# A change to a kernel

A Trainium2 kernel in Tile. Each change is traced through the code before it is run; then its result is given, and at the end why.

## The inputs

From the reference program:

~~~python
kernel_name = 'mk_macaron_d2_jaxref_r8_bc55f7'
~~~

The reference program's inputs, by name, type and shape:

~~~text
L0_attn_x: float32 [8, 512, 128]
L0_attn_Wq: float32 [1024, 128]
L0_attn_Wk: float32 [1024, 128]
L0_attn_Wv: float32 [1024, 128]
L0_attn_Wo: float32 [128, 1024]
L0_attn_bo: float32 [128]
L0_ffn_w_gate: float32 [352, 128]
L0_ffn_w_up: float32 [352, 128]
L0_ffn_w_down: float32 [128, 352]
L1_attn_w_qkv: float32 [6, 128, 384]
L1_attn_w_out: float32 [6, 128, 128]
L1_attn_b_out: float32 [6, 128]
L1_attn_gamma: float32 [6, 128]
L1_attn_beta: float32 [6, 128]
L1_ffn_Wg: float32 [8, 128]
L1_ffn_W1: float32 [8, 256, 128]
L1_ffn_W2: float32 [8, 256, 128]
L1_ffn_W3: float32 [8, 128, 256]
~~~

## The kernel

This version passes the check below.

~~~python
from contextlib import ExitStack
import concourse.bass as bass
from concourse import mybir
from concourse._compat import with_exitstack
from concourse.masks import make_identity
F32 = mybir.dt.float32
I32 = mybir.dt.int32
AF = mybir.ActivationFunctionType
ALU = mybir.AluOpType
AX = mybir.AxisListType
PSUM = bass.MemoryType.PSUM
P = 128
D = 128
NB = 8
TT = 512
NC = TT // P
GT = 4
HEADS, DH = 16, 64
NPAIR = HEADS // 2
FI = 352
FK = [(0, 128), (128, 128), (256, 96)]
BLOCK = 16
E = 8
HID = 256
DEPTH = 6
EPS = 1e-5
EXP_BITS = 0x7F800000
MAGIC = 1.5 * 2.0**22
TOWARD_ZERO = 1.0 - 2.0**-23
@with_exitstack
def macaron_kernel(
    ctx: ExitStack,
    tc,
    x_in: bass.AP,
    wqT: bass.AP,
    wkT: bass.AP,
    wvT: bass.AP,
    woT: bass.AP,
    bo: bass.AP,
    w_gate: bass.AP,
    w_up: bass.AP,
    w_down: bass.AP,
    w_qkv: bass.AP,
    w_vT: bass.AP,
    w_out: bass.AP,
    b_out: bass.AP,
    gammaT: bass.AP,
    betaT: bass.AP,
    wgT: bass.AP,
    w1T: bass.AP,
    w2T: bass.AP,
    w3T: bass.AP,
    out: bass.AP,
):
    nc = tc.nc
    const = ctx.enter_context(tc.tile_pool(name="const", bufs=1))
    stat = ctx.enter_context(tc.tile_pool(name="stat", bufs=2))
    norm = ctx.enter_context(tc.tile_pool(name="norm", bufs=3))
    route = ctx.enter_context(tc.tile_pool(name="route", bufs=2))
    misc = ctx.enter_context(tc.tile_pool(name="misc", bufs=1, space=PSUM))
    ident = const.tile([P, P], F32, name="ident")
    make_identity(nc, ident)
    eps = const.tile([P, 1], F32, name="eps")
    nc.vector.memset(eps, EPS)
    idx8 = const.tile([P, E], F32, name="idx8")
    for e in range(E):
        nc.vector.memset(idx8[:, e : e + 1], float(e - E))
    xs = []
    for t in range(NB):
        xt = const.tile([P, NC, D], F32, name=f"x{t}", tag=f"x{t}")
        xs.append(xt)
    def load_x(t):
        nc.sync.dma_start(xs[t], x_in[t].rearrange("(c p) d -> p c d", p=P))
    load_x(0)
    NW = 3 * P + 3 * P + FI
    wraw = const.tile([P, NW], F32, name="wraw")
    nc.vector.memset(wraw[:, 2 * P : 3 * P], 0.0)
    nc.vector.memset(wraw[:, 5 * P : 6 * P], 0.0)
    for i, w in enumerate((w_gate, w_up)):
        for r, (k0, kn) in enumerate(FK):
            col = (3 * i + r) * P
            nc.scalar.dma_start(wraw[:kn, col : col + P], w[k0 : k0 + kn, :])
    nc.scalar.dma_start(wraw[:, 6 * P :], w_down)
    for t in range(1, NB):
        load_x(t)
    def load(name, shape, src, engine):
        w = const.tile(shape, F32, name=name, tag=name)
        engine.dma_start(w, src)
        return w
    wq_sb = load("wq_sb", [P, HEADS * DH], wqT, nc.sync)
    wk_sb = load("wk_sb", [P, HEADS * DH], wkT, nc.sync)
    wv_sb = load("wv_sb", [P, HEADS * DH], wvT, nc.sync)
    wo_sb = load("wo_sb", [P, NPAIR, D], woT.rearrange("(k p) m -> p k m", p=P), nc.sync)
    bo_sb = load("bo_sb", [P, D], bo.partition_broadcast(P), nc.sync)
    wg_sb = load("wg_sb", [P, E], wgT, nc.sync)
    w1_sb = load("w1_sb", [P, E, HID], w1T, nc.sync)
    w2_sb = load("w2_sb", [P, E, HID], w2T, nc.sync)
    w3_sb = load(
        "w3_sb", [P, E, HID // P, D], w3T.rearrange("e (k p) d -> p e k d", p=P), nc.sync
    )
    wqkv_sb = load("wqkv_sb", [P, DEPTH, 2 * D], w_qkv[:, :, : 2 * D].rearrange("l d c -> d l c"), nc.sync)
    wvT_sb = load("wvT_sb", [P, DEPTH, D], w_vT.rearrange("l d c -> d l c"), nc.sync)
    wout_sb = load("wout_sb", [P, DEPTH, D], w_out.rearrange("l d c -> d l c"), nc.sync)
    bout_sb = load("bout_sb", [P, DEPTH, D], b_out.partition_broadcast(P), nc.sync)
    gamma_sb = load("gamma_sb", [P, DEPTH], gammaT, nc.sync)
    beta_sb = load("beta_sb", [P, DEPTH], betaT, nc.sync)
    def ln_stats(tiles):
        n = len(tiles) * NC
        st = stat.tile([P, n, 6], F32, name="st", tag="st")
        mv = stat.tile([P, n, 2], F32, name="mv", tag="mv", bufs=3)
        for i, xt in enumerate(tiles):
            for c in range(NC):
                nc.vector.bn_stats(st[:, i * NC + c, :], xt[:, c, :])
        for i in range(n):
            nc.vector.bn_aggr(mv[:, i, :], st[:, i, :])
        sd = stat.tile([P, n], F32, name="sd", tag="sd")
        nc.scalar.activation(sd, mv[:, :, 1], AF.Sqrt, bias=eps)
        rstd = stat.tile([P, n], F32, name="rstd", tag="rstd", bufs=3)
        nc.vector.reciprocal(rstd, sd)
        return mv, rstd
    def ln_apply(dst, xt, stats, i):
        mv, rstd = stats
        for c in range(NC):
            k = i * NC + c
            nc.vector.tensor_scalar(
                dst[:, c, :], xt[:, c, :], mv[:, k, 0:1], rstd[:, k : k + 1],
                ALU.subtract, ALU.mult,
            )
    def transpose4(src, name):
        ps = misc.tile([P, TT], F32, name=name, tag="misc")
        for c in range(NC):
            nc.tensor.transpose(ps[:, c * P : (c + 1) * P], src[:, c, :], ident)
        return ps
    def ln_transposed(dst, xt, stats, i):
        xh = norm.tile([P, NC, D], F32, name="xh", tag="xh")
        ln_apply(xh, xt, stats, i)
        ps = transpose4(xh, "xhT")
        nc.scalar.copy(dst, ps)
    def quantize(pool, src, tag, n):
        nb = n // BLOCK
        bc = [P, nb, BLOCK]
        def blocks(t):
            return t.rearrange("p (n k) -> p n k", k=BLOCK)
        sc = pool.tile([P, nb], F32, name=f"{tag}_sc", tag=f"{tag}_sc")
        nc.vector.tensor_reduce(sc, blocks(src), AX.X, ALU.max, apply_absolute_value=True)
        nc.vector.tensor_scalar(sc, sc, 1.0 / 6.0, 1e-12, ALU.mult, ALU.max)
        rs = pool.tile([P, nb], F32, name=f"{tag}_rs", tag=f"{tag}_rs")
        nc.vector.reciprocal(rs, sc)
        xn = pool.tile([P, n], F32, name=f"{tag}_xn", tag=f"{tag}_xn")
        nc.vector.tensor_tensor(blocks(xn), blocks(src), rs[:, :, None].to_broadcast(bc), ALU.mult)
        mg = pool.tile([P, n], F32, name=f"{tag}_mg", tag=f"{tag}_mg")
        nc.vector.tensor_scalar(
            mg.bitcast(I32), xn.bitcast(I32), EXP_BITS, None, ALU.bitwise_and
        )
        nc.vector.tensor_scalar(mg, mg, 1.0, MAGIC, ALU.max, ALU.mult)
        nc.vector.scalar_tensor_tensor(xn, xn, TOWARD_ZERO, mg, ALU.mult, ALU.add)
        nc.vector.tensor_tensor(xn, xn, mg, ALU.subtract)
        xq = pool.tile([P, n], F32, name=f"{tag}_xq", tag=f"{tag}_xq")
        nc.gpsimd.tensor_tensor(blocks(xq), blocks(xn), sc[:, :, None].to_broadcast(bc), ALU.mult)
        return xq
    wgu = const.tile([P, 2, FI], F32, name="wgu")
    wdn = const.tile([P, 3, D], F32, name="wdn")
    with tc.tile_pool(name="wq4", bufs=1) as wpool:
        wq4 = quantize(wpool, wraw, "w4", NW)
        for i in range(2):
            ps = misc.tile([P, TT], F32, name="wT", tag="misc")
            for r, (k0, kn) in enumerate(FK):
                col = (3 * i + r) * P
                nc.tensor.transpose(
                    ps[:, k0 : k0 + kn], wq4[:kn, col : col + P], ident[:kn, :kn]
                )
            nc.scalar.copy(wgu[:, i, :], ps[:, :FI])
        ps = misc.tile([P, TT], F32, name="wdT", tag="misc")
        for r, (k0, kn) in enumerate(FK):
            nc.tensor.transpose(
                ps[:kn, r * D : (r + 1) * D], wq4[:, 6 * P + k0 : 6 * P + k0 + kn], ident
            )
        nc.scalar.copy(wdn[:, 0:2, :].rearrange("p r d -> p (r d)"), ps[:, : 2 * D])
        nc.scalar.copy(wdn[:96, 2, :], ps[:96, 2 * D : 3 * D])
    def ffn4(ph):
        with tc.tile_pool(name=f"f{ph}_sb", bufs=2) as sb, tc.tile_pool(
            name=f"f{ph}_gu", bufs=2, space=PSUM
        ) as ps_gu, tc.tile_pool(name=f"f{ph}_t", bufs=3, space=PSUM) as ps_t:
            stats = {}
            def hidden(t):
                if t % GT == 0:
                    stats[t // GT] = ln_stats(xs[t : t + GT])
                xh = norm.tile([P, NC, D], F32, name="xh", tag="xh")
                ln_apply(xh, xs[t], stats[t // GT], t % GT)
                xq = quantize(sb, xh.rearrange("p c d -> p (c d)"), "x4", NC * D)
                pst = ps_t.tile([P, TT], F32, name="xqT_ps", tag="t")
                for c in range(NC):
                    nc.tensor.transpose(
                        pst[:, c * P : (c + 1) * P], xq[:, c * D : (c + 1) * D], ident
                    )
                xqT = sb.tile([P, TT], F32, name="xqT", tag="xqT")
                nc.scalar.copy(xqT, pst)
                h = sb.tile([P, NC, FI], F32, name="h", tag="h")
                for c in range(NC):
                    pg = ps_gu.tile([P, FI], F32, name="pg", tag="pg")
                    pu = ps_gu.tile([P, FI], F32, name="pu", tag="pu")
                    lhsT = xqT[:, c * P : (c + 1) * P]
                    nc.tensor.matmul(pg, lhsT, wgu[:, 0, :], start=True, stop=True)
                    nc.tensor.matmul(pu, lhsT, wgu[:, 1, :], start=True, stop=True)
                    sg = sb.tile([P, FI], F32, name="sg", tag="sg")
                    nc.scalar.activation(sg, pg, AF.Silu)
                    nc.vector.tensor_tensor(h[:, c, :], sg, pu, ALU.mult)
                return h
            def down(t, h):
                hq = quantize(sb, h.rearrange("p c f -> p (c f)"), "h4", NC * FI)
                hqT = sb.tile([P, 3, TT], F32, name="hqT", tag="hqT")
                for r, (k0, kn) in enumerate(FK):
                    pst = ps_t.tile([P, TT], F32, name="hqT_ps", tag="t")
                    for c in range(NC):
                        nc.tensor.transpose(
                            pst[:kn, c * P : (c + 1) * P],
                            hq[:, c * FI + k0 : c * FI + k0 + kn],
                            ident,
                        )
                    nc.scalar.copy(hqT[:kn, r, :], pst[:kn, :])
                py = ps_t.tile([P, NC, D], F32, name="py", tag="t")
                for c in range(NC):
                    for r, (k0, kn) in enumerate(FK):
                        nc.tensor.matmul(
                            py[:, c, :],
                            hqT[:kn, r, c * P : (c + 1) * P],
                            wdn[:kn, r, :],
                            start=(r == 0),
                            stop=(r == 2),
                        )
                nc.vector.scalar_tensor_tensor(xs[t], py, 0.5, xs[t], ALU.mult, ALU.add)
            h = hidden(0)
            for t in range(NB):
                ahead = hidden(t + 1) if t + 1 < NB else None
                down(t, h)
                h = ahead
    def attention():
        scale = DH**-0.5
        with tc.tile_pool(name="a_sb", bufs=2) as sb, tc.tile_pool(
            name="a_sc", bufs=2, space=PSUM
        ) as ps_s, tc.tile_pool(name="a_pt", bufs=2, space=PSUM) as ps_p, tc.tile_pool(
            name="a_o", bufs=1, space=PSUM
        ) as ps_o:
            stats, hTs, oTs = {}, {}, {}
            qTs, kTs, vs, pos, sums = {}, {}, {}, {}, {}
            probs, probsT = {}, {}
            NPT = NB * NPAIR
            def prepare(b):
                if b % GT == 0:
                    stats[b // GT] = ln_stats(xs[b : b + GT])
                hTs[b] = sb.tile([P, TT], F32, name="hT", tag="hT")
                ln_transposed(hTs[b], xs[b], stats[b // GT], b % GT)
                nc.gpsimd.tensor_tensor(
                    xs[b], xs[b], bo_sb[:, None, :].to_broadcast([P, NC, D]), ALU.add
                )
                oTs[b] = sb.tile([P, NPAIR, TT], F32, name="oT", tag="oT")
            def cols(g):
                return slice(g % NPAIR * P, (g % NPAIR + 1) * P)
            def project_q(g):
                ps = misc.tile([P, TT], F32, name="pq", tag="misc")
                nc.tensor.matmul(ps, wq_sb[:, cols(g)], hTs[g // NPAIR], start=True, stop=True)
                qTs[g] = sb.tile([P, TT], F32, name="qT", tag="qT")
                nc.scalar.mul(qTs[g], ps, scale)
            def project_k(g):
                ps = misc.tile([P, TT], F32, name="pk", tag="misc")
                nc.tensor.matmul(ps, wk_sb[:, cols(g)], hTs[g // NPAIR], start=True, stop=True)
                kTs[g] = sb.tile([P, TT], F32, name="kT", tag="kT")
                nc.scalar.copy(kTs[g], ps)
            def project_v(g):
                ps = misc.tile([P, NC, P], F32, name="pv", tag="misc")
                hT = hTs[g // NPAIR]
                for c in range(NC):
                    nc.tensor.matmul(
                        ps[:, c, :], hT[:, c * P : (c + 1) * P], wv_sb[:, cols(g)],
                        start=True, stop=True,
                    )
                vs[g] = sb.tile([P, NC, P], F32, name="v", tag="v")
                nc.scalar.copy(vs[g], ps)
            def scores(g, c):
                if c == 0:
                    sums[g] = sb.tile([P, NC * 2], F32, name="sums", tag="sums")
                ps = ps_s.tile([P, 2, TT], F32, name="pS", tag="pS")
                for j in range(2):
                    rows = slice(j * DH, (j + 1) * DH)
                    nc.tensor.matmul(
                        ps[:, j, :], qTs[g][rows, c * P : (c + 1) * P], kTs[g][rows, :],
                        start=True, stop=True,
                    )
                probs[g, c] = ps
            def softmax(g, c):
                ps = probs[g, c]
                nmax = sb.tile([P, 2], F32, name="nmax", tag="nmax", bufs=4)
                nc.vector.tensor_reduce(nmax, ps, AX.X, ALU.max, negate=True)
                pe = sb.tile([P, 2, TT], F32, name="pe", tag="pe", bufs=3)
                for j in range(2):
                    nc.scalar.activation(
                        pe[:, j, :], ps[:, j, :], AF.Exp, bias=nmax[:, j : j + 1],
                        accum_out=sums[g][:, 2 * c + j : 2 * c + j + 1],
                    )
                probs[g, c] = pe
            def transposes(g, c):
                if c == 0:
                    probsT[g] = sb.tile([P, 2, NC, TT], F32, name="aT", tag="aT")
                pe = probs.pop((g, c))
                for j in range(2):
                    ps = ps_p.tile([P, NC, P], F32, name="pT", tag="pT")
                    for k in range(NC):
                        nc.tensor.transpose(ps[:, k, :], pe[:, j, k * P : (k + 1) * P], ident)
                    dst = probsT[g][:, j, :, c * P : (c + 1) * P]
                    if j == 1 and c == 3:
                        nc.scalar.copy(dst, ps)
                    else:
                        nc.vector.tensor_copy(dst, ps)
            def times_v(g, ks):
                if ks[0] == 0:
                    pos[g] = ps_o.tile([P, TT], F32, name="po", tag="po")
                for k in ks:
                    for j in range(2):
                        rows = slice(j * DH, (j + 1) * DH)
                        nc.tensor.matmul(
                            pos[g][rows, :], vs[g][:, k, rows], probsT[g][:, j, k, :],
                            start=(k == 0), stop=(k == NC - 1),
                        )
            def finish(g):
                b, pr = divmod(g, NPAIR)
                del probsT[g]
                rsum = sb.tile([P, NC * 2], F32, name="rsum", tag="rsum")
                nc.vector.tensor_scalar(rsum, sums.pop(g), 1e-10, None, ALU.add)
                nc.vector.reciprocal(rsum, rsum)
                wide = sb.tile([P, NC, P], F32, name="wide", tag="wide", bufs=1)
                nc.gpsimd.tensor_copy(
                    wide.rearrange("p c (j d) -> p (c j) d", d=DH),
                    rsum[:, :, None].to_broadcast([P, NC * 2, DH]),
                )
                ps = transpose4(wide, "pr")
                r = sb.tile([P, TT], F32, name="r", tag="r", bufs=1)
                nc.scalar.copy(r, ps)
                nc.vector.tensor_tensor(oTs[b][:, pr, :], pos.pop(g), r, ALU.mult)
                if pr < NPAIR - 1:
                    return
                py = misc.tile([P, NC, D], F32, name="py", tag="misc")
                for c in range(NC):
                    for k in range(NPAIR):
                        nc.tensor.matmul(
                            py[:, c, :], oTs[b][:, k, c * P : (c + 1) * P], wo_sb[:, k, :],
                            start=(k == 0), stop=(k == NPAIR - 1),
                        )
                nc.vector.tensor_tensor(xs[b], py, xs[b], ALU.add)
            prepare(0)
            project_q(0)
            project_k(0)
            project_v(0)
            pe_order = ExitStack()
            pe_order.enter_context(tc.manual_schedule(engines={mybir.EngineType.PE}))
            for g in range(NPT + 1):
                new, old = g < NPT, g > 0
                nxt = g + 1 < NPT
                if new:
                    scores(g, 0)
                    scores(g, 1)
                    softmax(g, 0)
                    softmax(g, 1)
                if old:
                    transposes(g - 1, 2)
                    transposes(g - 1, 3)
                if new and g % NPAIR == NPAIR - 2 and g // NPAIR + 1 < NB:
                    prepare(g // NPAIR + 1)
                if nxt:
                    project_q(g + 1)
                if old:
                    times_v(g - 1, (0, 1))
                if new:
                    scores(g, 2)
                    scores(g, 3)
                    softmax(g, 2)
                    softmax(g, 3)
                if nxt:
                    project_k(g + 1)
                if new:
                    transposes(g, 0)
                    transposes(g, 1)
                if old:
                    times_v(g - 1, (2, 3))
                if nxt:
                    project_v(g + 1)
                if old:
                    finish(g - 1)
            pe_order.close()
    def first_max(G, n, m, oh):
        bc = [P, n, E]
        idx = idx8[:, None, :].to_broadcast(bc)
        nc.vector.tensor_reduce(m, G, AX.X, ALU.max)
        nc.vector.tensor_tensor(oh, G, m[:, :, None].to_broadcast(bc), ALU.is_equal)
        nc.vector.tensor_tensor(oh, oh, idx, ALU.mult)
        first = route.tile([P, n], F32, name="first", tag="first")
        nc.vector.tensor_reduce(first, oh, AX.X, ALU.min)
        nc.vector.tensor_tensor(oh, idx, first[:, :, None].to_broadcast(bc), ALU.is_equal)
    def moe_route(tiles):
        n = len(tiles) * NC
        bc = [P, n, E]
        stats = ln_stats(tiles)
        hT = route.tile([P, len(tiles), TT], F32, name="mhT", tag="mhT")
        for i, xt in enumerate(tiles):
            ln_transposed(hT[:, i, :], xt, stats, i)
        pg = misc.tile([P, n, E], F32, name="pgate", tag="misc")
        for k in range(n):
            i, c = divmod(k, NC)
            nc.tensor.matmul(
                pg[:, k, :], hT[:, i, c * P : (c + 1) * P], wg_sb, start=True, stop=True
            )
        G = route.tile(bc, F32, name="G", tag="G")
        nc.vector.tensor_copy(G, pg)
        m1 = route.tile([P, n], F32, name="m1", tag="m1")
        m2 = route.tile([P, n], F32, name="m2", tag="m2")
        oh1 = route.tile(bc, F32, name="oh1", tag="oh1")
        oh2 = route.tile(bc, F32, name="oh2", tag="oh2")
        first_max(G, n, m1, oh1)
        nc.vector.scalar_tensor_tensor(G, oh1, -3.0e38, G, ALU.mult, ALU.add)
        first_max(G, n, m2, oh2)
        nc.vector.tensor_tensor(m2, m2, m1, ALU.subtract)
        nc.scalar.activation(m2, m2, AF.Exp)
        nc.vector.tensor_scalar(m1, m2, 1.0, None, ALU.add)
        nc.vector.reciprocal(m1, m1)
        nc.vector.tensor_scalar(m1, m1, 0.5, None, ALU.mult)
        nc.vector.tensor_tensor(m2, m2, m1, ALU.mult)
        w = route.tile(bc, F32, name="wexp", tag="wexp")
        nc.vector.tensor_tensor(w, oh1, m1[:, :, None].to_broadcast(bc), ALU.mult)
        nc.vector.tensor_tensor(oh2, oh2, m2[:, :, None].to_broadcast(bc), ALU.mult)
        nc.vector.tensor_tensor(w, w, oh2, ALU.add)
        return hT, w
    def moe(ph, last):
        NH = HID // P
        with tc.tile_pool(name=f"m{ph}_sb", bufs=3) as sb, tc.tile_pool(
            name=f"m{ph}_h", bufs=2, space=PSUM
        ) as ps_h, tc.tile_pool(name=f"m{ph}_y", bufs=2, space=PSUM) as ps_y:
            def hidden(rhs, e):
                gT = sb.tile([P, NH, TT], F32, name="gT", tag="gT")
                for k in range(NH):
                    cols = slice(k * P, (k + 1) * P)
                    p1 = ps_h.tile([P, TT], F32, name="p1", tag="p1")
                    nc.tensor.matmul(p1, w1_sb[:, e, cols], rhs, start=True, stop=True)
                    p2 = ps_h.tile([P, TT], F32, name="p2", tag="p2")
                    nc.tensor.matmul(p2, w2_sb[:, e, cols], rhs, start=True, stop=True)
                    s = sb.tile([P, TT], F32, name="s", tag="s")
                    nc.scalar.activation(s, p1, AF.Silu)
                    nc.vector.tensor_tensor(gT[:, k, :], s, p2, ALU.mult)
                return gT
            def combine(t, e, gT, w):
                xt = xs[t]
                py = ps_y.tile([P, NC, D], F32, name="pym", tag="pym")
                for c in range(NC):
                    for k in range(NH):
                        nc.tensor.matmul(
                            py[:, c, :], gT[:, k, c * P : (c + 1) * P], w3_sb[:, e, k, :],
                            start=(k == 0), stop=(k == NH - 1),
                        )
                for c in range(NC):
                    kc = (t % GT) * NC + c
                    nc.vector.scalar_tensor_tensor(
                        xt[:, c, :], py[:, c, :], w[:, kc, e : e + 1], xt[:, c, :],
                        ALU.mult, ALU.add,
                    )
                if last and e == E - 1:
                    nc.sync.dma_start(out[t].rearrange("(c p) d -> p c d", p=P), xt)
            behind = None
            for t in range(NB):
                if t % GT == 0:
                    hT, w = moe_route(xs[t : t + GT])
                for e in range(E):
                    hidden_done = hidden(hT[:, t % GT, :], e)
                    if behind is not None:
                        combine(*behind)
                    behind = (t, e, hidden_done, w)
            combine(*behind)
    def linear_attention():
        with tc.tile_pool(name="l_y", bufs=1) as ypool, tc.tile_pool(
            name="l_sb", bufs=6
        ) as sb, tc.tile_pool(name="l_big", bufs=5, space=PSUM) as ps_b, tc.tile_pool(
            name="l_small", bufs=2, space=PSUM
        ) as ps_m:
            def layer(l, batches, ys):
                wq_l = wqkv_sb[:, l, 0:D]
                wk_l = wqkv_sb[:, l, D : 2 * D]
                stats = ln_stats([ys[b] for b in batches])
                hTs, eqs, rqs, eks, rks, ms = [], [], [], [], [], []
                for i, b in enumerate(batches):
                    y = ys[b]
                    xh = norm.tile([P, NC, D], F32, name="xh", tag="xh")
                    ln_apply(xh, y, stats, i)
                    ph = ps_b.tile([P, TT], F32, name="ph", tag="big")
                    for c in range(NC):
                        nc.tensor.transpose(ph[:, c * P : (c + 1) * P], xh[:, c, :], ident)
                    hT = sb.tile([P, TT], F32, name="lhT", tag="hT")
                    nc.scalar.activation(
                        hT, ph, AF.Identity,
                        scale=gamma_sb[:, l : l + 1], bias=beta_sb[:, l : l + 1],
                    )
                    hTs.append(hT)
                    nc.gpsimd.tensor_tensor(
                        y, y, bout_sb[:, l, None, :].to_broadcast([P, NC, D]), ALU.add
                    )
                for hT in hTs:
                    pq = ps_b.tile([P, TT], F32, name="lpq", tag="big")
                    nc.tensor.matmul(pq, wq_l, hT, start=True, stop=True)
                    nmq = sb.tile([P, 1], F32, name="nmq", tag="nmq")
                    nc.vector.tensor_reduce(nmq, pq, AX.X, ALU.max, negate=True)
                    eq = sb.tile([P, TT], F32, name="eq", tag="eq")
                    sq = sb.tile([P, 1], F32, name="sq", tag="sq")
                    nc.scalar.activation(eq, pq, AF.Exp, bias=nmq, accum_out=sq)
                    rq = sb.tile([P, 1], F32, name="rq", tag="rq")
                    nc.vector.reciprocal(rq, sq)
                    eqs.append(eq)
                    rqs.append(rq)
                    pk = ps_b.tile([P, NC, D], F32, name="lpk", tag="big")
                    for c in range(NC):
                        nc.tensor.matmul(
                            pk[:, c, :], hT[:, c * P : (c + 1) * P], wk_l, start=True, stop=True
                        )
                    nmk = sb.tile([P, NC], F32, name="nmk", tag="nmk")
                    nc.vector.tensor_reduce(nmk, pk, AX.X, ALU.max, negate=True)
                    ek = sb.tile([P, NC, D], F32, name="ek", tag="ek")
                    sk = sb.tile([P, NC], F32, name="sk", tag="sk")
                    for c in range(NC):
                        nc.scalar.activation(
                            ek[:, c, :], pk[:, c, :], AF.Exp, bias=nmk[:, c : c + 1],
                            accum_out=sk[:, c : c + 1],
                        )
                    rk = sb.tile([P, NC], F32, name="rk", tag="rk")
                    nc.vector.reciprocal(rk, sk)
                    eks.append(ek)
                    rks.append(rk)
                for i in range(len(batches)):
                    pqt = ps_b.tile([P, NC, D], F32, name="pqt", tag="big")
                    for c in range(NC):
                        nc.tensor.transpose(pqt[:, c, :], eqs[i][:, c * P : (c + 1) * P], ident)
                    eqt = sb.tile([P, NC, D], F32, name="eqt", tag="eqt")
                    nc.vector.tensor_tensor(
                        eqt, pqt, rks[i][:, :, None].to_broadcast([P, NC, D]), ALU.mult
                    )
                    eqs[i] = eqt
                for i in range(len(batches)):
                    pm = ps_m.tile([P, D], F32, name="pm", tag="small")
                    for c in range(NC):
                        nc.tensor.matmul(
                            pm, eqs[i][:, c, :], eks[i][:, c, :], start=(c == 0), stop=(c == NC - 1)
                        )
                    mT = sb.tile([P, D], F32, name="mT", tag="mT")
                    nc.vector.tensor_scalar(mT, pm, rqs[i], None, ALU.mult)
                    ms.append(mT)
                for i in range(len(batches)):
                    pm = ps_m.tile([P, D], F32, name="pm2", tag="small")
                    nc.tensor.matmul(pm, ms[i], wout_sb[:, l, :], start=True, stop=True)
                    ms[i] = sb.tile([P, D], F32, name="lm2", tag="m2")
                    nc.scalar.copy(ms[i], pm)
                for i in range(len(batches)):
                    pm = ps_m.tile([P, D], F32, name="pm3", tag="small")
                    nc.tensor.matmul(pm, wvT_sb[:, l, :], ms[i], start=True, stop=True)
                    ms[i] = sb.tile([P, D], F32, name="lm3", tag="m3")
                    nc.scalar.copy(ms[i], pm)
                for i, b in enumerate(batches):
                    po = ps_b.tile([P, NC, D], F32, name="lpo", tag="big")
                    for c in range(NC):
                        nc.tensor.matmul(
                            po[:, c, :], hTs[i][:, c * P : (c + 1) * P], ms[i], start=True, stop=True
                        )
                    nc.vector.tensor_tensor(ys[b], po, ys[b], ALU.add)
                    if l == DEPTH - 1:
                        nc.gpsimd.tensor_tensor(xs[b], xs[b], ys[b], ALU.add)
            ys = []
            for b in range(NB):
                if b % GT == 0:
                    stats = ln_stats(xs[b : b + GT])
                y = ypool.tile([P, NC, D], F32, name=f"y{b}", tag=f"y{b}")
                ln_apply(y, xs[b], stats, b % GT)
                ys.append(y)
            for l in range(DEPTH):
                for g in range(NB // GT):
                    layer(l, list(range(g * GT, (g + 1) * GT)), ys)
    ffn4(0)
    attention()
    ffn4(1)
    moe(0, last=False)
    linear_attention()
    moe(1, last=True)
def _layouts(inputs):
    import numpy as np
    a = {k: np.asarray(v) for k, v in inputs.items()}
    return {
        "x": a["L0_attn_x"],
        "wqT": a["L0_attn_Wq"].T,
        "wkT": a["L0_attn_Wk"].T,
        "wvT": a["L0_attn_Wv"].T,
        "woT": a["L0_attn_Wo"].T,
        "bo": a["L0_attn_bo"],
        "w_gate": a["L0_ffn_w_gate"],
        "w_up": a["L0_ffn_w_up"],
        "w_down": a["L0_ffn_w_down"],
        "w_qkv": a["L1_attn_w_qkv"],
        "w_vT": a["L1_attn_w_qkv"][:, :, 2 * D :].transpose(0, 2, 1),
        "w_out": a["L1_attn_w_out"],
        "b_out": a["L1_attn_b_out"],
        "gammaT": a["L1_attn_gamma"].T,
        "betaT": a["L1_attn_beta"].T,
        "wgT": a["L1_ffn_Wg"].T,
        "w1T": a["L1_ffn_W1"].transpose(2, 0, 1),
        "w2T": a["L1_ffn_W2"].transpose(2, 0, 1),
        "w3T": a["L1_ffn_W3"].transpose(0, 2, 1),
    }
def kernel(**inputs):
    import numpy as np
    import concourse.bacc as bacc
    import concourse.tile as tile
    from concourse.bass_utils import run_bass_kernel_spmd
    nc = bacc.Bacc("TRN2", target_bir_lowering=False, num_devices=1)
    arrays, args = {}, []
    for name, v in _layouts(inputs).items():
        v = np.ascontiguousarray(v)
        arrays[f"in_{name}"] = v
        args.append(
            nc.dram_tensor(f"in_{name}", v.shape, mybir.dt.from_np(v.dtype), kind="ExternalInput").ap()
        )
    args.append(nc.dram_tensor("out_0", (NB, TT, D), F32, kind="ExternalOutput").ap())
    with tile.TileContext(nc) as tc:
        macaron_kernel(tc, *args)
    r = run_bass_kernel_spmd(nc, [arrays], core_ids=[0])
    return r.results[0]["out_0"]
~~~

## The check

Each version is built for the chip and then run in the instruction-level simulator with its race detector on. The run must end, and the outputs must be finite and agree with the reference within bounds. A version can fail by a data race, a semaphore race, a deadlock, NaN or inf, wrong values, a read of memory that it has not written, or a refusal by the build. The simulator fills memory that was never written with NaN and refuses most reads of bytes that still belong to an earlier tile. Tile gives a tile its slot at its first write; tiles of one tag take their slots in the order in which the code first writes them, while other ready work may be reordered; a deadlock over slots is found when the kernel is built.

## Change 1, to the kernel above

~~~diff
--- before.py
+++ after.py
@@ -242,7 +242,7 @@
             name="a_o", bufs=1, space=PSUM
         ) as ps_o:
             stats, hTs, oTs = {}, {}, {}
-            qTs, kTs, vs, pos, sums = {}, {}, {}, {}, {}
+            qTs, kTs, vs, pos, sums, rs = {}, {}, {}, {}, {}, {}
             probs, probsT = {}, {}
             NPT = NB * NPAIR
             def prepare(b):
@@ -321,9 +321,7 @@
                             pos[g][rows, :], vs[g][:, k, rows], probsT[g][:, j, k, :],
                             start=(k == 0), stop=(k == NC - 1),
                         )
-            def finish(g):
-                b, pr = divmod(g, NPAIR)
-                del probsT[g]
+            def spread(g):
                 rsum = sb.tile([P, NC * 2], F32, name="rsum", tag="rsum")
                 nc.vector.tensor_scalar(rsum, sums.pop(g), 1e-10, None, ALU.add)
                 nc.vector.reciprocal(rsum, rsum)
@@ -333,11 +331,13 @@
                     rsum[:, :, None].to_broadcast([P, NC * 2, DH]),
                 )
                 ps = transpose4(wide, "pr")
-                r = sb.tile([P, TT], F32, name="r", tag="r", bufs=1)
-                nc.scalar.copy(r, ps)
-                nc.vector.tensor_tensor(oTs[b][:, pr, :], pos.pop(g), r, ALU.mult)
-                if pr < NPAIR - 1:
-                    return
+                rs[g] = sb.tile([P, TT], F32, name="r", tag="r", bufs=1)
+                nc.scalar.copy(rs[g], ps)
+            def finish(g):
+                b, pr = divmod(g, NPAIR)
+                del probsT[g]
+                nc.vector.tensor_tensor(oTs[b][:, pr, :], pos.pop(g), rs.pop(g), ALU.mult)
+            def project_out(b):
                 py = misc.tile([P, NC, D], F32, name="py", tag="misc")
                 for c in range(NC):
                     for k in range(NPAIR):
@@ -353,8 +353,7 @@
             pe_order = ExitStack()
             pe_order.enter_context(tc.manual_schedule(engines={mybir.EngineType.PE}))
             for g in range(NPT + 1):
-                new, old = g < NPT, g > 0
-                nxt = g + 1 < NPT
+                new, old, nxt = g < NPT, g > 0, g + 1 < NPT
                 if new:
                     scores(g, 0)
                     scores(g, 1)
@@ -362,11 +361,12 @@
                     softmax(g, 1)
                 if old:
                     transposes(g - 1, 2)
-                    transposes(g - 1, 3)
-                if new and g % NPAIR == NPAIR - 2 and g // NPAIR + 1 < NB:
-                    prepare(g // NPAIR + 1)
                 if nxt:
                     project_q(g + 1)
+                if old:
+                    transposes(g - 1, 3)
+                if nxt:
+                    project_k(g + 1)
                 if old:
                     times_v(g - 1, (0, 1))
                 if new:
@@ -374,17 +374,19 @@
                     scores(g, 3)
                     softmax(g, 2)
                     softmax(g, 3)
+                    transposes(g, 0)
                 if nxt:
-                    project_k(g + 1)
+                    project_v(g + 1)
                 if new:
-                    transposes(g, 0)
                     transposes(g, 1)
                 if old:
+                    spread(g - 1)
                     times_v(g - 1, (2, 3))
-                if nxt:
-                    project_v(g + 1)
-                if old:
                     finish(g - 1)
+                    if g % NPAIR == 0:
+                        project_out(g // NPAIR - 1)
+                if g % NPAIR == NPAIR - 3 and g // NPAIR + 1 < NB:
+                    prepare(g // NPAIR + 1)
             pe_order.close()
     def first_max(G, n, m, oh):
         bc = [P, n, E]
~~~

### Trace

1. The diff, hunk by hunk.
- The `qTs, ... sums` line gains a dict `rs`.
- `finish` is cut at its head. `spread(g)` takes the `rsum` and `wide` work and the `transpose4(wide, "pr")`. These touch SBUF tags `rsum` (2 slots) and `wide` (1), and PSUM tag `misc` (1).
- The tile of tag `r` (1 slot) is now held in `rs[g]`. `finish` keeps only the product of `pos.pop(g)` and `rs.pop(g)`.
- The output projection becomes `project_out(b)`, on tag `misc`.
- `new, old, nxt` are merged on one line.
- `transposes(g - 1, 3)` moves behind `project_q(g + 1)`, and `project_k(g + 1)` moves up before `times_v(g - 1, (0, 1))`. These touch tags `pT`, `qT`, `kT` and `misc`.
- `transposes(g, 0)` moves up, and `project_v(g + 1)` moves before `transposes(g, 1)`, touching tags `v` and `misc`.
- `spread(g - 1)` comes before `times_v(g - 1, (2, 3))`, then `finish`, then `project_out` when `g % 8 == 0`, then `prepare` when `g % 8 == 5`.

2. Names. `rs[g-1]` is written in `spread(g - 1)` and popped in `finish(g - 1)` of the same trip. `sums.pop(g)` occurs once, in `spread`. The `quantize` function has its own local `rs`, in another scope. `probsT[g-1]` is deleted in `finish`, after `times_v(g - 1, (2, 3))`. `project_out(g // NPAIR - 1)` gives 0 at g=8 and 7 at g=64, each after `finish(7)` or `finish(63)`. It reads `oTs[b]` and `xs[b]`. All names resolve.

3. PSUM total. `pS` takes 2 slots of 4 KiB, which is 4 banks. `pT` takes 2 banks, `po` 1 and `misc` 1. The sum is 8 banks, unchanged, and the Trainium skill's PSUM page gives 8 per partition. SBUF tags and slot counts are unchanged.

4. Does `project_k(g + 1)`, moved earlier, overwrite a live `kT`? Tag `kT` has 2 slots. At g=1, `kTs[2]` takes the slot of `kTs[0]`, whose last reader is `scores(0, 3)` in trip 0. `kTs[1]`, still needed by `scores(1, 2)`, is in the other slot. The same holds for `qT`. On `misc`, `pk` waits for `nc.scalar.mul(qTs[g], ps, scale)`, which needs only a free `qT` slot. This closes.

5. Does `pe` (3 slots) still turn over? At g=1 the live tiles are pe(0,2), pe(0,3) and pe(1,0). pe(1,1) waits for `transposes(0, 2)`, which follows on the PE and needs pe(0,2) and `pT` slots emptied by copies. pe(1,2) waits for `transposes(0, 3)`, which comes before `scores(1, 2)`. pe(1,3) waits for `transposes(1, 0)`, which needs pe(1,0) and a `pT` slot emptied by copies. `scores(1, 2)` and `scores(1, 3)` need the `pS` slots of (1,0) and (1,1), freed by softmaxes that are already feasible. This closes.

6. `prepare` timing. prepare(1) runs at the end of g=5, and its first use is `project_q(8)` at g=7. prepare(2) runs at g=13. `oTs[2]` needs the slot of `oTs[0]`, last read in `project_out(0)` at g=8. `hTs[2]` needs the slot of `hTs[0]`, last read by `project_v(7)` at g=6. At g=61, `61 // 8 + 1 < 8` is false, so it is skipped. The transposes in prepare use `misc` after `finish`. This closes.

7. Tag `v`, which has 2 slots because `a_sb` has `bufs=2` and `vs[g] = sb.tile([P, NC, P], F32, name="v", tag="v")` overrides nothing.
- Before the loop: `vs[0]` is in slot 0.
- g=0: `project_v(1)` puts `vs[1]` in slot 1. `old` is false, so there is no spread and no times_v.
- g=1: `times_v(0, (0, 1))` has read part of `vs[0]`. Then `project_v(2)` issues four matmuls into `misc` and `nc.scalar.copy(vs[g], ps)` as the first write of `vs[2]`. That write needs the slot of `vs[0]`.
- The remaining readers of `vs[0]` are the matmuls `vs[g][:, k, rows]` of `times_v(0, (2, 3))`. They come later in trip 1, and a tile is released only after all its accessors.

Can the copy simply wait until those matmuls have run? That depends on what stands between them on the PE.

8. PE order in trip 1 after `project_v(2)` is: `transposes(1, 1)`, then the four transposes of `transpose4(wide, "pr")` from `spread(0)`, then `times_v(0, (2, 3))`. The whole loop lies inside `tc.manual_schedule(engines={mybir.EngineType.PE})`, named `pe_order`, so the PE keeps the written order and times_v cannot be lifted over the spread. The "pr" tile is `misc.tile([P, TT], F32, name=name, tag="misc")`, in a pool with `bufs=1`. Its first write needs the `misc` slot that `pv` of `project_v(2)` holds. `pv` is released only after its reader `nc.scalar.copy(vs[2], ps)`.

The chain is then:
- the "pr" transposes wait for the release of `pv`;
- the release of `pv` waits for the copy to `vs[2]`;
- that copy waits for the slot of `vs[0]`;
- that slot waits for `times_v(0, (2, 3))`;
- `times_v(0, (2, 3))` stands behind the "pr" transposes on the PE.

This is a closed cycle.

9. Is there a way out? `misc` tiles are first written in code order, so "pr" cannot pass ahead of `pv`. `vs[1]` is still needed by times_v(1), in trip 2, so slot 1 is not free either. Reordering the scalar or vector work does not help, since no link depends on it. In the old order `project_v(g + 1)` stood after `times_v(g - 1, (2, 3))`, and the "pr" transposes came later, so the `v` slot was freed first.

10. Remaining places. `po` has one slot: `times_v(g - 1, (0, 1))` waits for the `finish(g - 2)` product, issued in the trip before. `aT` has two slots: `probsT[1]` is written in trip 1 while `probsT[0]` is live, and `probsT[2]` needs `times_v(0, (2, 3))`, a trip earlier in code. `r` and `wide` have one slot each, with readers in the preceding trip. None adds a fault.

11. Weighing. The cycle of step 8 involves one `misc` slot, two `v` slots and the fixed PE order. It arises at g=1 on every schedule, before any value could be wrong. It is a slot deadlock, so the build should find it while it schedules the attention phase. No race or stale read is met earlier.

Verdict before the run: it deadlocks (chance of passing: 3 in 100).

### Result

The version deadlocked.

~~~text
DeadlockException: Deadlock detected!
Tile xh_4870 (needed by I-4871, InstTensorScalarPtr from kernel.py::125) is waiting for a slot of tag 'xh' (without tag= or offset=, a tile's tag is its name) of pool 'norm' (bufs=3); all of that tag's slots are held by xh_1832, xh_2832, xh_3832.
Tile v_1324 (needed by I-1325, InstTensorCopy from kernel.py::278) is waiting for a slot of tag 'v' (without tag= or offset=, a tile's tag is its name) of pool 'a_sb' (bufs=2); all of that tag's slots are held by v_1159, v_1222.
Tile pr_1343 (needed by I-1344, InstMatmult from kernel.py::132) is waiting for a slot of tag 'misc' of pool 'misc' (bufs=1); all of that tag's slots are held by pv_1319.
Tile wide_1460 (needed by I-1461, InstTensorCopy from kernel.py::329) is waiting for a slot of tag 'wide' (without tag= or offset=, a tile's tag is its name) of pool 'a_sb' (bufs=1); all of that tag's slots are held by wide_1341.
If the tiles on a line above must be live at the same time, raise bufs= for their tag or give some of them another tag.
  line 625, in kernel: with tile.TileContext(nc) as tc:
~~~

## Trying a fix

Step 8 found this fault: v_1324 waits on v_1159 and v_1222, and pr_1343 waits on pv_1319 in `misc`. The xh and wide lines follow from the stalled PE. A repair must put `spread(g - 1)` ahead of `project_v(g + 1)`; a third `v` slot would cost SBUF.

~~~diff
--- before.py
+++ after.py
@@ -376,4 +376,6 @@
                     softmax(g, 3)
                     transposes(g, 0)
+                if old:
+                    spread(g - 1)
                 if nxt:
                     project_v(g + 1)
@@ -381,5 +383,4 @@
                     transposes(g, 1)
                 if old:
-                    spread(g - 1)
                     times_v(g - 1, (2, 3))
                     finish(g - 1)
~~~

The `pr` tile now needs only the release of `pk`, whose `kT` slot is free, and an `r` slot freed by `finish(g - 2)`. The `pv` copy may wait for `times_v(g - 1, (2, 3))`, since only `transposes(g, 1)` stands between, and it uses no `misc`. The next `misc` tile comes after `times_v`. No slot count or space total changes. The remaining risk is a fault in later trips that the first one hid, which seems small. Chance of passing: 93 in 100.

The patched version passed the check.

The run confirms that the slot cycle is gone and that no second fault lay behind it in the check; the patched version was not run on a chip. The patch cures the fault and gives up only the place of `spread(g - 1)` behind `project_v(g + 1)` and `transposes(g, 1)`. "A repair must put" is too strong: `project_v(g + 1)` could go behind `times_v(g - 1, (2, 3))`. "needs only the release of `pk`" fails at g=63 and g=64, which have no `project_k`. The `r` slot is needed by the copy out of `pr`, and so for the release of `pr`, not for its first write.

## Why change 1 failed

The rule comes from the code and the message: a slot is freed only after its tile's last reader. On an engine with a fixed order, that reader may not stand behind work that needs a slot which only the waiting write can free. Before the change, `project_v(g + 1)` came after `times_v(g - 1, (2, 3))`, so the `v` slot was free for the copy.

On a chip. The build stops while the instructions are being ordered, so no program exists and nothing reaches a chip.

The trace in hindsight. Steps 7 and 8 decided it, and they hold: the two `v` slots, the one `misc` slot and the written PE order make the cycle at g=1.

The patched version keeps every slot count and the rest of the new order. It therefore bears out, as far as the check goes, what steps 4, 5, 6 and 10 closed by reasoning: the slots of `kT`, `qT`, `pe`, `hT`, `oT`, `po`, `aT`, `r` and `wide` turn over. The `spread` that it runs stands earlier than the one traced, so for `r` and `wide` it tests a slightly different order.

To carry over. When a change moves a producer ahead of the last reader of the tile whose slot it reuses, list what stands between them on the engine whose order is fixed. If any of it needs a slot that only the waiting write can free, such as the one slot of a PSUM tag that holds the write's own source, the order closes into a deadlock.
